# A change to a kernel

A Trainium2 kernel in raw Bass. Each change is traced through the code before it is run; then its result is given, and at the end why.

## The inputs

From the reference program:

~~~python
kernel_name = 'mk_xattn_ffn_d4_seqx_r8_3784f4'
~~~

The reference program's inputs, by name, type and shape:

~~~text
x: float32 [8, 256, 128]
ctx_1024: float32 [8, 512, 128]
fside_BxS2_0: float32 [8, 512]
mask_Bx1xSxS2_ik0: int32 [8, 1, 256, 512]
mask_BxS2_bf1: bool [8, 512]
L0_ffn_router_w: float32 [16, 128]
L0_ffn_router_b: float32 [16]
L0_ffn_w1: float32 [512, 128]
L0_ffn_b1: float32 [512]
L0_ffn_w2: float32 [128, 512]
L0_ffn_b2: float32 [128]
L1_xattn_Wv: float32 [128, 128]
L1_xattn_Wk: float32 [128, 128]
L1_xattn_Wq: float32 [128, 128]
L1_xattn_Wo: float32 [128, 128]
L1_xattn_bo: float32 [128]
L1_ffn_norm1_w: float32 [128]
L1_ffn_w1: float32 [512, 128]
L1_ffn_act_scale: float32 [1]
L1_ffn_act_bias: float32 [1]
L1_ffn_norm2_w: float32 [512]
L1_ffn_w2: float32 [128, 512]
L2_xattn_Wq: float32 [1024, 128]
L2_xattn_Wkv: float32 [2048, 128]
L2_xattn_Wout: float32 [128, 1024]
L2_xattn_b_out: float32 [128]
L2_ffn_wqkv: float32 [2, 128, 1536]
L2_ffn_q_scale: float32 [2, 64]
L2_ffn_k_scale: float32 [2, 64]
L2_ffn_wo: float32 [2, 512, 128]
L2_ffn_ln_g: float32 [2, 128]
L2_ffn_ln_b: float32 [2, 128]
L2_ffn_w1: float32 [2, 128, 682]
L2_ffn_b1: float32 [2, 682]
L2_ffn_w2: float32 [2, 341, 128]
L2_ffn_b2: float32 [2, 128]
L3_xattn_wq: float32 [128, 128]
L3_xattn_bq: float32 [128]
L3_xattn_wk: float32 [128, 128]
L3_xattn_bk: float32 [128]
L3_xattn_wv: float32 [128, 128]
L3_xattn_bv: float32 [128]
L3_xattn_wo: float32 [128, 128]
L3_xattn_bo: float32 [128]
L3_ffn_clip_x: float32 [1]
L3_ffn_clip_down: float32 [1]
L3_ffn_w_gate: float32 [352, 128]
L3_ffn_w_up: float32 [352, 128]
L3_ffn_w_down: float32 [128, 352]
~~~

## The kernel

This version passes the check below. Parts that the changes do not touch are left out, as marked.

~~~python
import numpy as np
import concourse.bass as bass
from concourse import mybir
from contextlib import ExitStack
F32 = mybir.dt.float32
BF16 = mybir.dt.bfloat16
I32 = mybir.dt.int32
U8 = mybir.dt.uint8
ACT = mybir.ActivationFunctionType
ALU = mybir.AluOpType
AX = mybir.AxisListType
P = 128
# ... lines 13 to 27 left out
        self.before = 0
# ... lines 29 to 137 left out
    at = 0
# ... lines 139 to 318 left out
        at = first(at0 + f)
# ... lines 320 to 476 left out
def head_attention(m, tag, hd, wq, wk, wv, wo, bo, bq=None, bk=None, bv=None, mask=None, key_mask=None, key_bias=None):
# ... lines 478 to 491 left out
    DEEP, RING = (4, 2) if small else (2, 4)
# ... lines 493 to 499 left out
    after = {LAST: 1, SUMS: 2, OUT: 14 if small else 9}
    after.update({SPREAD + n: 3 + DEEP + n for n in range(OUT - SPREAD)})
# ... lines 502 to 508 left out
    assert max(after[f] for f in range(Q, V)) < UNITS - DEEP and max(after[f] for f in range(GROUP)) < UNITS - 1
    with ExitStack() as ctx:
# ... lines 511 to 526 left out
        probs = [sb(f"probs{n}", [P, KV]) for n in range(2 * DEEP)]
        minus_s = [sb(f"minus_s{n}", [P, KV]) for n in range(2 * DEEP)]
# ... lines 529 to 568 left out
        ring = Ring([psum(m, ctx, f"ring{n}_{tag}", [P, 512]) for n in range(RING)], m.filled, m.drained, PER,
                    lead=TURNS + (TURNS if small else 0) + GROUP - Q)
        T0 = 1 if small else 0
        s_ps = [psum(m, ctx, f"s_ps{n}_{tag}", [P, KV]) for n in range(DEEP)]
# ... lines 573 to 577 left out
        turn = lambda i, u, f: (i, u, order.index(f))
# ... lines 579 to 581 left out
        def bank_before(b_i, u, c):
            g = c // (G * TPB) - 2
            return turn(b_i, u, GROUP + g) if g >= 0 else turn(b_i, u, LAST) if g == -1 else turn(*last_turn(b_i, u), GROUP + NG + g)
# ... lines 585 to 591 left out
        with nc.Block() as block:
            @block.sync
            def _(sp):
# ... lines 595 to 648 left out
                with sp.Fori(0, PAIRS) as i:
                    for u in range(2):
                        if small:
                            sp.wait_ge(*ring.full(*turn(i, u, GROUP)))
# ... lines 653 to 667 left out
            def _(pool):
# ... lines 669 to 712 left out
                with pool.Fori(0, PAIRS) as i:
                    for u in range(2):
                        split_inv(2 * i + u)
                        if small:
                            pool.wait_ge(*ring.empty(*turn(i, u, K)))
# ... lines 718 to 721 left out
            def _(dve):
# ... lines 723 to 746 left out
                def drain(i, u, f, at):
                    if SPREAD <= f < OUT:
                        if f == SPREAD:
                            dve.wait_ge(*(ring.empty(*turn(i, u, LAST)) if i is not PAIRS else ring.empty(PAIRS, 0, LAST)))
# ... lines 751 to 779 left out
                def maximum(i, u, n):
# ... lines 781 to 784 left out
                    dve.tensor_tensor_reduce(out=minus_s[n % (2 * DEEP)][:], in0=s_ps[n % DEEP][:], in1=added(u, n), scale=-1.0, scalar=3e38,
# ... lines 786 to 790 left out
                for n in range(DEEP):
                    maximum(0, 0, n)
                with dve.Fori(0, PAIRS) as i:
                    for u in range(2):
                        b = 2 * i + u
                        for n in range(DEEP, UNITS + DEEP):
                            c = n - DEEP
# ... lines 798 to 805 left out
                            for f in due[c]:
                                drain(i, u, f, turn(i, u, f))
# ... lines 808 to 813 left out
            def _(act):
# ... lines 815 to 859 left out
                def exponential(i, u, n):
                    h, j = divmod(n, TPB)
                    act.wait_ge(*m.max_ready.after(UNITS * (2 * i + u) + n + 1))
                    act.activation(probs[n % (2 * DEEP)][:], minus_s[n % (2 * DEEP)][:], ACT.Exp, bias=nmax[:, u, n:n + 1], scale=-1.0,
                                   accum_out=sums[:, u, j, h:h + 1]).then_inc(m.probs_ready.sem, 1)
                for n in range(DEEP):
                    exponential(0, 0, n)
                with act.Fori(0, PAIRS) as i:
                    for u in range(2):
                        b = 2 * i + u
                        for n in range(DEEP, UNITS + DEEP):
                            c = n - DEEP + 1
# ... lines 872 to 877 left out
                            for f in due[n - DEEP]:
                                drain(i, u, f, turn(i, u, f))
# ... lines 880 to 882 left out
            def _(pe):
# ... lines 884 to 949 left out
                def scores(i, u, n):
                    h, j = divmod(n, TPB)
                    out = s_ps[n % DEEP][:]
# ... lines 953 to 983 left out
                for f in range(max(0, TURNS - RING), TURNS):
# ... lines 985 to 987 left out
                for f in range(max(V, GROUP - RING), GROUP):
                    pe.wait_ge(*ring.empty(*prepared(f)))
                for n in range(DEEP):
# ... lines 991 to 993 left out
                with pe.Fori(0, PAIRS) as i:
                    for u in range(2):
                        b = 2 * i + u
                        for n in range(UNITS):
                            if n + DEEP == UNITS:
                                for f in range(max(Q, V - RING), V):
                                    pe.wait_ge(*ring.empty(*turn(i, u, f)))
                            pe.wait_ge(*m.max_ready.after(UNITS * b + n + 1))
                            scores(*ahead(i, u, n + DEEP))
                            pe.wait_ge(*m.probs_ready.after(UNITS * b + n + 1))
                            pe.wait_ge(*m.unit_copied[n % 2].after(UNITS // 2 * b + n // 2))
                            for c in range(CPB):
                                ins = pe.transpose(t_ps[n % 2][:, c * P:(c + 1) * P], probs[n % (2 * DEEP)][:, c * P:(c + 1) * P],
                                                   k["ident"])
                            ins.then_inc(m.turned.sem, 1)
                            for f, half in steps[n]:
                                if in_halves(f):
                                    group_outputs(i, u, f, turn(i, u, f), [half])
                                else:
                                    fill(i, u, f, turn(i, u, f))
                        for f in range(max(V, GROUP - 4), GROUP):
                            pe.wait_ge(*ring.empty(*turn(i, u, f)))
# ... lines 1016 to 1020 left out
        for s, n in ((m.loaded, 16 * NLOAD), (m.step, NSTEP), (m.ready_made, 1), (m.qk_loaded, 16 * NQK), (m.zeroed, NFIRST + NLATER), (m.streamed[0], per_load * (PAIRS + 1)),
# ... lines 1022 to 1025 left out
                     (m.scores_ready, UNITS * B + DEEP), (m.max_ready, UNITS * B + DEEP), (m.probs_ready, UNITS * B + DEEP), (m.turned, UNITS * B + (bv is not None)),
# ... lines 1027 to 1180 left out
                    act.activation(rows, rows, ACT.Square).then_inc(m.h_squared.sem, 1)
                    act.wait_ge(*m.h_squared.after(i + 1))
                    act.sem_inc(m.passed.sem, 1)
                    act.activation(rows, rows, ACT.Identity, scale=gain[:, 0:1], bias=offset[:, 0:1]).then_inc(m.squared_affine.sem, 1)
                    act.wait_ge(*m.squared_affine.after(i + 1))
                    act.sem_inc(m.passed.sem, 1)
                    for j in range(TS):
                        act.activation(junk[:, j, :], h[:, bass.ds(TS * i + j, 1), :].rearrange("p t n -> p (t n)"), ACT.Square,
                                       accum_out=ss[1][:, bass.ds(TS * i + j, 1)]).then_inc(m.squares_summed.sem, 1)
                def copy_turned(i):
                    for u in range(2):
                        act.wait_ge(*m.turned.after(2 * i + u + 1))
                        act.activation(hqT[:, bass.ds(TS * i + 2 * u, 2), :].rearrange("p t n -> p (t n)"), t_ps[u][:].bitcast(BF16), ACT.Copy)\
                            .then_inc(m.turned_copied.sem, 1)
                looped(act, square_hidden, copy_turned)
            @block.tensor
            def _(pe):
                pe.wait_ge(*m.ready_made.after(1))
                pe.matmul(w_ps[:], k["ones"], wsum[:], start=True, stop=True).then_inc(m.max_spread.sem, 1)
                pe.wait_ge(*m.x_quantised.after(1))
                for u in range(2):
                    for j in range(NT // 2):
                        ins = pe.transpose(t_ps[u][:].bitcast(BF16)[:, j * P:(j + 1) * P], xq[:, u * NT // 2 + j, :], k["ident_bf"])
                    ins.then_inc(m.x_turned.sem, 1)
                pe.wait_ge(*m.ready_made.after(2))
                pe.wait_ge(*m.turned_copied.after(2))
                def hidden(i):
                    for j in range(TS):
                        if not isinstance(i, int):
                            pe.wait_ge(*m.act_step.after(TS * (i - 1) + j + 1))
                        pe.matmul(h_ps[j][:], xqT[:, bass.ds((TS * i + j) * P, P)], wq[:, 0, :], start=True, stop=True)\
                            .then_inc(m.scores_ready.sem, 1)
                def output(i):
                    pe.wait_ge(*m.x_quantised.after(i + 2))
                    for u in range(2):
                        pe.wait_ge(*m.turned_copied.after(2 * i + u + 1))
                        for j in range(2):
                            for c in range(HC):
                                ins = pe.transpose(t_ps[u][:].bitcast(BF16)[:, (j * HC + c) * P:(j * HC + c + 1) * P],
                                                   hq[:, bass.ds(TS * i + 2 * u + j, 1), c * P:(c + 1) * P].rearrange("p t n -> p (t n)"),
                                                   k["ident_bf"])
                        ins.then_inc(m.turned.sem, 1)
                    pe.wait_ge(*m.x_updated.after(i))
                    for u in range(2):
                        pe.wait_ge(*m.turned_copied.after(2 * i + u + 3))
                        for j in range(2):
                            t = 2 * u + j
                            for c in range(HC):
                                ins = pe.matmul(y_ps[:, t * D:(t + 1) * D],
                                                hqT[:, bass.ds(TS * i + t, 1), c * P:(c + 1) * P].rearrange("p t n -> p (t n)"),
                                                wq[:, 1, c * D:(c + 1) * D], start=(c == 0), stop=(c == HC - 1))
                    ins.then_inc(m.pv_done.sem, 1)
                looped(pe, hidden, output)
        norm.close(1)
        for s, n in ((m.loaded, 96), (m.ready_made, 2), (m.max_spread, 1), (m.step, SETUP + 6 + NT + ROW_STEPS * STEPS),
                     (m.squares_ready, 1 + STEPS), (m.powers_ready, 1 + STEPS), (m.scales_ready, 1 + STEPS), (m.act_step, NT),
                     (m.squares_summed, 2 * NT), (m.h_squared, STEPS), (m.squared_affine, STEPS), (m.scores_ready, NT),
                     (m.x_quantised, 1 + STEPS), (m.x_turned, 2), (m.turned, 2 * STEPS), (m.turned_copied, 2 + 2 * STEPS),
                     (m.pv_done, STEPS), (m.x_updated, STEPS)):
            s.before += n
def shift_tokens(m, pe, dve, act, ring, first, hb):
    x, k = m.x, m.consts
    half, tiles = D // 2, NT // 2
    if dve is not None:
        dve.tensor_copy(hb[:, :, 0:half], x[:, :, 0:half]).then_inc(m.unshifted.sem, 1)
    for w in range(2):
        at = first(w)
        bank = ring.bank(*at[1:])[:].rearrange("p (t e) -> p t e", e=half)
        if pe is not None:
            pe.wait_ge(*ring.free(*at))
            pe.matmul(bank, k["shift"], x[:, tiles * w:tiles * (w + 1), half:D], start=True, stop=False)
            pe.matmul(bank[:, 1:tiles:2, :], k["last"], x[:, tiles * w:tiles * (w + 1):2, half:D], start=False, stop=True)\
                .then_inc(ring.fills(*at[1:]), 1)
        if act is not None:
            act.wait_ge(*ring.full(*at))
            act.activation(hb[:, tiles * w:tiles * (w + 1), half:D], bank, ACT.Copy).then_inc(ring.drains(*at[1:]), 1)
def local_attention(m, layer):
    nc, d, x, k = m.nc, m.dram, m.x, m.consts
    NH, HD = 8, 64
    INNER = NH * HD
# ... lines 1261 to 1267 stand in the diff
    LAST = V + TPB
    SUMS = LAST + 1
    SPREAD = SUMS + 1
    OUT = SPREAD + NG // 2
    GROUP = OUT + 1
    PER = GROUP + NG - 1
    after = {QK: 1, QK + 1: 1, QK + 2: 2, QK + 3: 3, LAST: 1, SUMS: 2, TURN: 2, TURN + 1: 3, TURN + 2: 3, TURN + 3: 4, SPREAD: 5,
             SPREAD + 1: 5, V: 6, V + 1: 6, OUT: 7}
    after.update({GROUP + g: 2 * g + 3 for g in range(NG - 1)})
    order = sorted(range(PER), key=lambda f: (after[f], f < GROUP, f))
    due = [[f for f in order if after[f] == n] for n in range(NH)]
    SHIFTS, TURNS = 2, NT // 4
    AHEAD_OF_LOOP = [(0, f) for f in range(LAST)] + [(1, f) for f in range(QK, TURN)]
    CHAIN = 3 * TPB
    with ExitStack() as ctx:
        sb = lambda name, shape, dt=F32: sbuf(m, ctx, f"{name}_l2a{layer}", shape, dt)
        wqkv = sb("wqkv", [P, 3 * INNER])
        wo = sb("wo", [P, NG, D])
        scales = sb("scales", [P, 2, HD])
        ta, tb = sb("ta", [P, 2, TPB, HD]), sb("tb", [P, 2, TPB, HD])
        hb = sb("hb", [P, NT, D])
        hT = sb("hT", [P, (B + 3) * S])
        hs = [sb(f"hs{u}", [P, S]) for u in range(2)]
        qk = sb("qk", [P, TPB, 2, NH, HD])
        sq = sb("sq", [P, TPB, 2 * INNER])
        ss = sb("ss", [P, TPB, 2 * NH])
        ssc, rn = sb("ssc", [P, TPB * 2 * NH]), sb("rn", [P, TPB * 2 * NH])
        own, other = sb("own", [P, TPB, 2, NH, HD]), sb("other", [P, TPB, 2, NH, HD])
        q = [sb(f"q{u}", [P, NH, S]) for u in range(2)]
        kT = [sb(f"kT{u}", [P, NG, S]) for u in range(2)]
        v = [sb(f"v{u}", [P, TPB, INNER]) for u in range(2)]
        nmax = sb("nmax", [P, 2, NH * TPB])
        sums = sb("sums", [P, 2, TPB, NH])
        inv, inv_rest, nothing = [sb(n, [P, TPB * NH]) for n in ("inv", "inv_rest", "nothing")]
        inv_parts = sb("inv_parts", [P, TPB, 3, HEADS], BF16)
        invT = sb("invT", [P, S], BF16)
        minus_s = [sb(f"minus_s{n}", [P, BAND]) for n in range(2 * DEEP)]
        probs = [sb(f"probs{n}", [P, BAND]) for n in range(2 * DEEP)]
        pT = [sb(f"pT{n}", [P, 2, 3, P]) for n in range(2)]
        o = [sb(f"o{u}", [P, NG, S]) for u in range(2)]
        ring = Ring([psum(m, ctx, f"ring{n}_l2a{layer}", [P, 512]) for n in range(RING)], m.filled, m.drained, PER,
                    lead=SHIFTS + TURNS + len(AHEAD_OF_LOOP))
        s_ps = [psum(m, ctx, f"s_ps{n}_l2a{layer}", [P, 512]) for n in range(DEEP)]
        t_ps = [psum(m, ctx, f"t_ps{n}_l2a{layer}", [P, 512]) for n in range(2)]
        first = lambda f: (0, 0, f - ring.lead)
        prepared = lambda b, f: first(SHIFTS + TURNS + AHEAD_OF_LOOP.index((b, f)))
        turn = lambda i, u, f: (i, u, order.index(f))
        last_turn = lambda i, u: (i - 1 + u, 1 - u)
        ahead = lambda i, u, n: (i, u, n) if n < NH else (i + u, 1 - u, n - NH)
        def group_before(i, u, g):
            return turn(i, u, GROUP + g - 2) if g >= 2 else turn(i, u, LAST) if g == 1 else turn(*last_turn(i, u), GROUP + NG + g - 2)
        with nc.Block() as block:
            @block.sync
            def _(sp):
                for dst, src in ((wqkv[:], d["L2_ffn_wqkv"][layer]),
                                 (wo[:], d["L2_ffn_wo"][layer].rearrange("(g p) n -> p g n", p=P)),
                                 (scales[:, 0, :], d["L2_ffn_q_scale"][layer].partition_broadcast(P)),
                                 (scales[:, 1, :], d["L2_ffn_k_scale"][layer].partition_broadcast(P))):
                    sp.dma_start(dst, src).then_inc(m.loaded.sem, 16)
                sp.wait_ge(*m.loaded.after(64))
            @block.gpsimd
            def _(pool):
                zeros = [hT[:, B * S:], o[1][:], nothing[:], inv_parts[:], invT[:]] + [t[:] for t in q]
                for t in zeros:
                    pool.memset(t, 0.0).then_inc(m.zeroed.sem, 1)
                pool.memset(sums[:, 1], 1.0).then_inc(m.zeroed.sem, 1)
                pool.wait_ge(*m.ready_made.after(6))
                pool.sem_inc(m.passed.sem, 1)
                pool.wait_ge(*m.zeroed.after(8))
                pool.sem_inc(m.passed.sem, 1)
                def split_inv(b):
                    part = lambda r: inv_parts[:, :, r, 0:NH]
                    heads = lambda t: t[:].rearrange("p (t h) -> p t h", h=NH)
                    pool.wait_ge(*m.sums_inverted.after(b + 1))
                    pool.tensor_tensor(part(0), heads(inv), heads(nothing), ALU.add).then_inc(m.inv_step.sem, 1)
                    pool.wait_ge(*m.inv_step.after(3 * b + 1))
                    pool.tensor_tensor(heads(inv_rest), heads(inv), part(0), ALU.subtract).then_inc(m.inv_step.sem, 1)
                    pool.wait_ge(*m.inv_step.after(3 * b + 2))
                    pool.tensor_tensor(part(1), heads(inv_rest), heads(nothing), ALU.add).then_inc(m.inv_step.sem, 1)
                    pool.wait_ge(*m.inv_step.after(3 * b + 3))
# ... lines 1348 to 1364 left out
                with pool.Fori(0, PAIRS) as i:
                    for u in range(2):
                        split_inv(2 * i + u)
                        rotate(2 * i + u + 2, lambda f: turn(i, u, f))
                split_inv(B)
            @block.vector
            def _(dve):
# ... lines 1372 to 1375 left out
                    fa = k[a].rearrange("p (t e) -> p t e", e=HD)
                    fb = k[bb].rearrange("p (t e) -> p t e", e=HD)
                    dve.tensor_tensor(ta[:, w], fa, sc(0, HD), ALU.mult).then_inc(m.ready_made.sem, 1)
                    dve.tensor_tensor(tb[:, w, :, 0:32], fb[:, :, 0:32], sc(32, 32), ALU.mult).then_inc(m.ready_made.sem, 1)
                    dve.tensor_tensor(tb[:, w, :, 32:64], fb[:, :, 32:64], sc(0, 32), ALU.mult).then_inc(m.ready_made.sem, 1)
                dve.wait_ge(*m.ready_made.after(6))
                dve.wait_ge(*m.zeroed.after(8))
                dve.sem_inc(m.passed.sem, 1)
                def sum_squares(b, j):
                    dve.wait_ge(*m.h_squared.after(TPB * b + j + 1))
                    dve.tensor_reduce(ss[:, j, :], sq[:, j].rearrange("p (h e) -> p h e", e=HD), AX.X, ALU.add)\
                        .then_inc(m.step.sem, 1)
                    if j == TPB - 1:
                        dve.wait_ge(*m.step.after(CHAIN * b + 2 * TPB - 1))
                        dve.tensor_scalar(ssc[:], ss[:].rearrange("p t h -> p (t h)"), 1e-24, None, ALU.max)\
                            .then_inc(m.squares_ready.sem, 1)
                def own_part(b, j, at):
                    if not isinstance(b, int):
                        dve.wait_ge(*ring.full(*at(TURN + 2 * j + 1)))
                    elif b > 0:
                        dve.wait_ge(*ring.full(*prepared(b - 1, TURN + 2 * j + 1)))
                    dve.wait_ge(*ring.empty(*at(QK + 2 * j + 1)))
                    dve.tensor_tensor(own[:, j], qk[:, j], ta[:, :, j, :].unsqueeze(2).to_broadcast([P, 2, NH, HD]), ALU.mult)\
                        .then_inc(m.step.sem, 1)
                def normalise(b, j):
                    if j == 0:
                        dve.wait_ge(*m.step.after(CHAIN * b + 2 * TPB))
                    dve.wait_ge(*m.rotated.after(4 * TPB * b + 4 * (j + 1)))
                    flat = lambda t: t[:, j].rearrange("p w h e -> p (w h e)")
                    dve.tensor_tensor(flat(own), flat(own), flat(other), ALU.add).then_inc(m.step.sem, 1)
                    dve.wait_ge(*m.step.after(CHAIN * b + 2 * TPB + j + 1))
                    dve.wait_ge(*m.powers_ready.after(b + 1))
                    heads = own[:, j].rearrange("p w h e -> p (w h) e")
                    dve.tensor_tensor(heads, heads, rn[:, j * 2 * NH:(j + 1) * 2 * NH].unsqueeze(2).to_broadcast([P, 2 * NH, HD]),
                                      ALU.mult).then_inc(m.normed.sem, 1)
                def drain(i, u, f, at):
                    if SPREAD <= f < OUT:
                        if f == SPREAD:
                            dve.wait_ge(*(ring.empty(*turn(i, u, LAST)) if i is not PAIRS else ring.empty(PAIRS, 0, 0)))
                        dve.wait_ge(*ring.full(*at))
                        g = 2 * (f - SPREAD)
                        og = o[1 - u][:, g:g + 2, :].rearrange("p g t -> p (g t)")
                        dve.tensor_tensor(og, ring.bank(*at[1:])[:], og, ALU.mult).then_inc(ring.drains(*at[1:]), 1)
                    if f == OUT:
                        dve.wait_ge(*ring.full(*at))
                        rows = m.y_padded[:, bass.ds(TPB * (2 * i + u), TPB), :]
                        dve.tensor_tensor(rows, ring.bank(*at[1:])[:, 0:TPB * D].rearrange("p (t d) -> p t d", d=D), rows, ALU.add)\
                            .then_inc(ring.drains(*at[1:]), 1)
                def invert_sums(b, u):
                    dve.wait_ge(*m.probs_ready.after(TPB * NH * b))
                    dve.wait_ge(*m.inv_split.after(b))
                    dve.reciprocal(inv[:], sums[:, 1 - u].rearrange("p t h -> p (t h)")).then_inc(m.sums_inverted.sem, 1)
                for b in range(2):
                    at = lambda f: prepared(b, f)
                    for j in range(TPB):
                        sum_squares(b, j)
                        own_part(b, j, at)
                    if b == 0:
                        dve.memset(v[1][:], 0.0).then_inc(m.zeroed.sem, 1)
                        dve.memset(pT[(NG - 1) % 2][:], 0.0).then_inc(m.zeroed.sem, 1)
                        for j in range(TPB):
                            normalise(b, j)
                def maxima(i, u, n):
                    dve.wait_ge(*m.scores_ready.after(NH * (2 * i + u) + n + 1))
                    dve.sem_inc(m.passed.sem, 1)
                    for j, cols in enumerate(TILES):
                        dve.tensor_tensor_reduce(out=minus_s[n % (2 * DEEP)][:, cols], in0=s_ps[n % DEEP][:, cols], in1=k["band"][:, cols],
                                                 scale=-1.0, scalar=3e38, op0=ALU.add, op1=ALU.min,
                                                 accum_out=nmax[:, u, TPB * n + j:TPB * n + j + 1]).then_inc(m.max_ready.sem, 1)
                for n in range(DEEP):
                    maxima(0, 0, n)
                with dve.Fori(0, PAIRS) as i:
                    for u in range(2):
                        b = 2 * i + u
                        at = lambda f: turn(i, u, f)
                        for n in range(DEEP, NH + DEEP):
                            c = n - DEEP
                            maxima(*ahead(i, u, n))
                            if c % 2 == 0:
                                dve.wait_ge(*ring.full(*group_before(i, u, c // 2)))
                            dve.wait_ge(*m.turned.after(NH * b + c + 1))
                            dve.tensor_copy(pT[c // 2 % 2][:, c % 2].rearrange("p c t -> p (c t)"), t_ps[c % 2][:, 0:BAND])\
                                .then_inc(m.turned_copied.sem, 1)
                            for f in due[c]:
                                drain(i, u, f, turn(i, u, f))
                            if c == 0:
# ... lines 1462 to 1474 stand in the diff
                    drain(PAIRS, 0, f, (PAIRS, 0, n))
            @block.scalar
            def _(act):
                shift_tokens(m, None, None, act, ring, first, hb)
                def square(b, j, at):
                    for w in range(2):
                        act.wait_ge(*ring.empty(*at(QK + 2 * j + w)))
                    act.activation(sq[:, j], qk[:, j].rearrange("p w h e -> p (w h e)"), ACT.Square).then_inc(m.h_squared.sem, 1)
                def drain(i, u, f, at):
                    if QK <= f < TURN:
                        j, w = divmod(f - QK, 2)
                        act.wait_ge(*ring.full(*at))
                        act.activation(qk[:, j, w].rearrange("p h e -> p (h e)"), ring.bank(*at[1:])[:], ACT.Copy)\
                            .then_inc(ring.drains(*at[1:]), 1)
                    if TURN <= f < V and (f - TURN) % 2 == 0:
                        cols = slice((f - TURN) // 2 * P, ((f - TURN) // 2 + 1) * P)
                        act.wait_ge(*ring.full(*at))
                        bank = ring.bank(*at[1:])[:].rearrange("p (g t) -> p g t", t=P)
                        act.activation(q[1 - u][0:HD, 0:NH:2, cols], bank[0:HD], ACT.Copy)
                        act.activation(q[1 - u][HD:P, 1:NH:2, cols], bank[HD:P], ACT.Copy).then_inc(ring.drains(*at[1:]), 1)
                    if TURN <= f < V and (f - TURN) % 2:
                        j = (f - TURN) // 2
                        act.wait_ge(*ring.full(*at))
                        act.activation(kT[1 - u][:, :, j * P:(j + 1) * P], ring.bank(*at[1:])[:].rearrange("p (g t) -> p g t", t=P), ACT.Copy)\
                            .then_inc(ring.drains(*at[1:]), 1)
                    if V <= f < LAST:
                        act.wait_ge(*ring.full(*at))
                        act.activation(v[1 - u][:, f - V, :], ring.bank(*at[1:])[:], ACT.Copy).then_inc(ring.drains(*at[1:]), 1)
                    if f == SUMS:
                        act.wait_ge(*ring.full(*at))
                        act.activation(invT[0:3 * HEADS, :], ring.bank(*at[1:])[0:3 * HEADS, 0:S], ACT.Copy).then_inc(ring.drains(*at[1:]), 1)
                    if f == LAST or f >= GROUP:
                        act.wait_ge(*ring.full(*at))
                        act.activation(o[1 - u][:, NG - 1, :] if f == LAST else o[u][:, f - GROUP, :], ring.bank(*at[1:])[:, 0:S], ACT.Copy).then_inc(ring.drains(*at[1:]), 1)
                for f in range(TURNS):
                    at = first(SHIFTS + f)
                    act.wait_ge(*ring.full(*at))
                    act.activation(hT[:, f * 512:(f + 1) * 512], ring.bank(*at[1:])[:], ACT.Copy).then_inc(ring.drains(*at[1:]), 1)
                act.wait_ge(*m.zeroed.after(8))
                for f in range(TURNS):
                    act.wait_ge(*ring.empty(*first(SHIFTS + f)))
                for b in (1, 2):
                    act.activation(hs[b % 2][:], hT[:, b * S:(b + 1) * S], ACT.Copy).then_inc(m.h_moved.sem, 1)
                for b, f in AHEAD_OF_LOOP:
                    drain(-1, 1, f, prepared(b, f))
                    if f in (QK + 1, QK + 3):
                        square(b, (f - QK) // 2, lambda f: prepared(b, f))
                def exponentials(i, u, n):
                    for j, cols in enumerate(TILES):
                        act.wait_ge(*m.max_ready.after(TPB * (NH * (2 * i + u) + n) + j + 1))
                        act.activation(probs[n % (2 * DEEP)][:, cols], minus_s[n % (2 * DEEP)][:, cols], ACT.Exp,
                                       bias=nmax[:, u, TPB * n + j:TPB * n + j + 1], scale=-1.0,
                                       accum_out=sums[:, u, j, n:n + 1]).then_inc(m.probs_ready.sem, 1)
                for n in range(DEEP):
                    exponentials(0, 0, n)
                with act.Fori(0, PAIRS) as i:
                    for u in range(2):
                        b = 2 * i + u
                        for n in range(DEEP, NH + DEEP):
# ... lines 1534 to 1541 stand in the diff
                for n, f in enumerate(range(LAST, GROUP)):
                    drain(PAIRS, 0, f, (PAIRS, 0, n))
            @block.tensor
            def _(pe):
                shift_tokens(m, pe, None, None, ring, first, hb)
                pe.wait_ge(*m.unshifted.after(1))
                for f in range(SHIFTS):
                    pe.wait_ge(*ring.empty(*first(f)))
                for f in range(TURNS):
                    at = first(SHIFTS + f)
                    pe.wait_ge(*ring.free(*at))
                    for j in range(4):
                        ins = pe.transpose(ring.bank(*at[1:])[:, j * P:(j + 1) * P], hb[:, 4 * f + j, :], k["ident"])
                    ins.then_inc(ring.fills(*at[1:]), 1)
                pe.wait_ge(*m.loaded.after(64))
                for f in range(TURNS):
                    pe.wait_ge(*ring.empty(*first(SHIFTS + f)))
                pe.wait_ge(*m.zeroed.after(8))
                def fill(i, u, f, at, ahead=None):
                    b = 2 * i + u
                    bank = ring.bank(*at[1:])
                    if f < TURN:
                        j, w = divmod(f - QK, 2)
                        if ahead is None and f == QK:
                            pe.wait_ge(*m.h_moved.after(b + 2))
                        pe.wait_ge(*ring.free(*at))
                        tokens = hs[u][:, j * P:(j + 1) * P] if ahead is None else hT[:, (TPB * ahead + j) * P:(TPB * ahead + j + 1) * P]
                        ins = pe.matmul(bank[:], tokens, wqkv[:, w * INNER:(w + 1) * INNER], start=True, stop=True)
                    elif f < V:
                        j, w = divmod(f - TURN, 2)
                        pe.wait_ge(*m.normed.after(TPB * (b + 1) + j + 1))
                        pe.wait_ge(*ring.free(*at))
                        for g in range(NG):
                            ins = pe.transpose(bank[:, g * P:(g + 1) * P], own[:, j, w, 2 * g:2 * g + 2, :].rearrange("p h e -> p (h e)"),
                                               k["ident"])
                    elif f < LAST:
                        j = f - V
                        pe.wait_ge(*ring.free(*at))
                        tokens = hs[1 - u][:, j * P:(j + 1) * P] if ahead is None else hT[:, (TPB * ahead + j) * P:(TPB * ahead + j + 1) * P]
                        ins = pe.matmul(bank[:], tokens, wqkv[:, 2 * INNER:], start=True, stop=True)
                    elif f == SUMS:
                        pe.wait_ge(*m.inv_split.after(b + 1))
                        pe.wait_ge(*ring.free(*at))
                        for j in range(TPB):
                            ins = pe.matmul(bank[0:3 * HEADS, j * P:(j + 1) * P], inv_parts[:, j].rearrange("p r h -> p (r h)"), k["ident_bf"],
                                            start=True, stop=True)
                    elif SPREAD <= f < OUT:
                        if f == SPREAD:
                            pe.wait_ge(*(ring.empty(*turn(i, u, SUMS)) if i is not PAIRS else ring.empty(PAIRS, 0, SUMS - LAST)))
                        pe.wait_ge(*ring.free(*at))
                        for t in range(2):
                            g = 2 * (f - SPREAD) + t
                            ins = pe.matmul(bank[:, t * S:(t + 1) * S], k["spread2_bf"][:, g * P:(g + 1) * P], invT[:], start=True, stop=True)
                    elif f == OUT:
                        pe.wait_ge(*ring.free(*at))
                        pe.wait_ge(*(ring.empty(*turn(i, u, OUT - 1)) if i is not PAIRS else ring.empty(PAIRS, 0, OUT - 1 - LAST)))
                        for j in range(TPB):
                            for g in range(NG):
                                ins = pe.matmul(bank[:, j * D:(j + 1) * D], o[1 - u][:, g, j * P:(j + 1) * P], wo[:, g, :], start=(g == 0),
                                                stop=(g == NG - 1))
                    else:
                        of, g = (1 - u, NG - 1) if f == LAST else (u, f - GROUP)
                        pe.wait_ge(*m.turned_copied.after(NH * b + (0 if f == LAST else 2 * (g + 1))))
                        pe.wait_ge(*ring.free(*at))
                        for c in range(TPB):
                            for hh in range(2):
                                rows = slice(HD * hh, HD * (hh + 1))
                                vc = v[of][:, c, (2 * g + hh) * HD:(2 * g + hh + 1) * HD]
                                if c == 0:
                                    ins = pe.matmul(bank[rows, 0:S], vc, pT[g % 2][:, hh, 0:2, :].rearrange("p c t -> p (c t)"),
                                                    start=True, stop=False)
                                else:
                                    ins = pe.matmul(bank[rows, P:S], vc, pT[g % 2][:, hh, 2, :], start=False, stop=True)
                    ins.then_inc(ring.fills(*at[1:]), 1)
                def scores(i, u, n):
                    out = s_ps[n % DEEP]
                    pe.matmul(out[:, 0:P], q[u][:, n, 0:P], kT[u][:, n // 2, 0:P], start=True, stop=True)
                    pe.matmul(out[:, P:BAND], q[u][:, n, P:S], kT[u][:, n // 2, :], start=True, stop=True)\
                        .then_inc(m.scores_ready.sem, 1)
                for b, f in AHEAD_OF_LOOP:
# ... lines 1622 to 1624 left out
                for n in range(DEEP):
                    scores(0, 0, n)
                pe.wait_ge(*m.zeroed.after(10))
                with pe.Fori(0, PAIRS) as i:
                    for u in range(2):
                        b = 2 * i + u
                        for n in range(NH):
                            if n + DEEP == NH:
                                for f in range(TURN, V):
                                    pe.wait_ge(*ring.empty(*turn(i, u, f)))
                            pe.wait_ge(*m.max_ready.after(TPB * (NH * b + n + 1)))
                            scores(*ahead(i, u, n + DEEP))
                            pe.wait_ge(*m.probs_ready.after(TPB * (NH * b + n + 1)))
                            pe.wait_ge(*m.turned_copied.after(NH * b + n - 1))
                            for c in range(3):
                                ins = pe.transpose(t_ps[n % 2][:, c * P:(c + 1) * P], probs[n % (2 * DEEP)][:, c * P:(c + 1) * P], k["ident"])
                            ins.then_inc(m.turned.sem, 1)
                            for f in due[n]:
                                fill(i, u, f, turn(i, u, f))
                        for f in range(V, LAST):
                            pe.wait_ge(*ring.empty(*turn(i, u, f)))
# ... lines 1646 to 1648 left out
        for s, n in ((m.loaded, 64), (m.ready_made, 6), (m.step, CHAIN * (B + 2) - TPB), (m.inv_step, 3 * (B + 1)), (m.inv_split, B + 1), (m.unshifted, 1), (m.zeroed, 10), (m.h_moved, B + 2),
                     (m.h_squared, TPB * (B + 2)), (m.rotated, 4 * TPB * (B + 2)), (m.squares_ready, B + 2), (m.powers_ready, B + 2),
                     (m.normed, TPB * (B + 1)), (m.scores_ready, NH * B + DEEP), (m.max_ready, TPB * (NH * B + DEEP)),
                     (m.probs_ready, TPB * (NH * B + DEEP)), (m.turned, NH * B), (m.turned_copied, NH * B), (m.sums_inverted, B + 1)):
# ... lines 1653 to 2110 left out
~~~

## The check

Each version is built for the chip and then run in the instruction-level simulator with its race detector on. The run must end, and the outputs must be finite and agree with the reference within bounds. A version can fail by a data race, a semaphore race, a deadlock, NaN or inf, wrong values, a read of memory that it has not written, or a refusal by the build. The simulator fills memory that was never written with NaN and refuses most reads of bytes that still belong to an earlier tile.

## Change 1, to the kernel above

~~~diff
--- before.py
+++ after.py
@@ -1261,7 +1261,7 @@
     NG = NH // 2
     BAND = 3 * P
     TILES = (slice(0, P), slice(P, BAND))
-    DEEP, RING = 2, 4
+    DEEP, RING = 4, 2
     QK = 0
     TURN = QK + 2 * TPB
     V = TURN + 2 * TPB
@@ -1462,13 +1462,13 @@
                                 invert_sums(b, u)
                             if c < TPB:
                                 normalise(b + 1, c)
-                            if n == 5:
+                            if c == 3:
                                 sum_squares(b + 2, 0)
-                            if n == 6:
+                            if c == 4:
                                 own_part(b + 2, 0, at)
-                            if n == 7:
+                            if c == 5:
                                 sum_squares(b + 2, 1)
-                            if n == 8:
+                            if c == 6:
                                 own_part(b + 2, 1, at)
                 invert_sums(B, 0)
                 for n, f in enumerate(range(LAST, GROUP)):
@@ -1534,8 +1534,8 @@
                             exponentials(*ahead(i, u, n))
                             for f in due[n - DEEP]:
                                 drain(i, u, f, turn(i, u, f))
-                            if n in (4, 6):
-                                square(b + 2, (n - 4) // 2, lambda f: turn(i, u, f))
+                            if n - DEEP in (2, 4):
+                                square(b + 2, (n - DEEP - 2) // 2, lambda f: turn(i, u, f))
                         act.wait_ge(*ring.full(*turn(i, u, V + TPB - 1)))
                         act.sem_inc(m.passed.sem, 1)
                         act.activation(hs[1 - u][:], hT[:, bass.ds((b + 3) * S, S)], ACT.Copy).then_inc(m.h_moved.sem, 1)
~~~

### Trace

1. The diff, in order.
   - `DEEP, RING = 4, 2` in `local_attention`: 4 `s_ps` banks instead of 2, 2 ring banks instead of 4, 8 `minus_s` and 8 `probs` tiles instead of 4 each. The indices `n % DEEP` and `n % (2 * DEEP)` change, as do all loops `range(DEEP, NH + DEEP)`, `ahead`, and the PE test `n + DEEP == NH`.
   - DVE: four tests move from `n == 5..8` to `c == 3..6`. They touch `sq`, `ss`, `own` and the semaphores `step`, `squares_ready`.
   - ACT: the `square` test moves from `n in (4, 6)` to `n - DEEP in (2, 4)`. It touches `sq`, `qk`, `h_squared`.
   - `after`, `order`, `due` and `group_before` are not in the diff.

2. Sizes. The ring bank view in `shift_tokens` fills 512 columns with NT/2 tiles of D/2, so NT·D = 2048. The transposes put a tile into 128 partitions, which fits D = 128 and NT = 16. TPB is 2, since TILES and `hs` split S into P-wide parts, so S = 256. NH = 8 and NG = 4. PSUM before: 4 + 2 + 2 = 8 banks of [P, 512] F32, 2 KiB each. After: 2 + 4 + 2 = 8. The Trainium skill's PSUM page gives 8 banks per partition, so the space holds. SBUF grows by 8 tiles of 384·4 = 1536 bytes, 12,288 bytes. The printed tiles of this scope come to roughly 126,000 bytes before that, about 138,000 after. The constants outside the scope are left out, so no full total can be formed, but nothing printed points to the limit.

3. DVE hunk. With the old DEEP of 2, n = 5, 6, 7, 8 meant c = 3, 4, 5, 6. The new tests name exactly those c. The chain on `m.step` keeps its order: two `normalise` adds at c = 0, 1, then `sum_squares` at 3, `own_part` at 4, and again at 5 and 6. This hunk keeps the schedule relative to c.

4. ACT hunk. Old n = 4, 6 meant n − 2 = 2, 4; the new index `(n - DEEP - 2) // 2` gives 0 and 1. `square(b + 2, 0)` at 2 needs QK and QK+1, which `after` puts at 1; `square(b + 2, 1)` at 4 needs QK+2 at 2 and QK+3 at 3. Each is drained earlier on ACT's own stream, so the `ring.empty` waits can be met.

5. Score banks with DEEP 4. Before `scores(*ahead(i, u, n + DEEP))` PE waits on `m.max_ready.after(TPB * (NH * b + n + 1))`. For n = 0 that is 2, both maxima of unit 0; then unit 4 overwrites `s_ps[0]`. For n = 3, value 8, then unit 7 overwrites `s_ps[3]`. DVE's read is thus complete before the rewrite. For `probs`, unit n + 8 reuses the tile of unit n. ACT reaches unit n + 8 through DVE's `max_ready` for it, which comes after scores of n + 8, issued four PE trips after transpose n; DVE has also passed `m.turned` for n by then. That closes.

6. Ring numbering. LAST = 10, SUMS = 11, SPREAD = 12, OUT = 14, GROUP = 15, PER = 18, with QK = 0..3, TURN = 4..7, V = 8, 9. The lists `due` are:
   - 1: [0, 1, 10]
   - 2: [2, 4, 11]
   - 3: [15, 3, 5, 6]
   - 4: [7]
   - 5: [16, 12, 13]
   - 6: [8, 9]
   - 7: [17, 14]
   
   So TURN+3, fill 7, is in `due[4]`, at position 10 of `order`.

7. Could two ring banks stall PE in trips 1 to 3? At n = 1, fills 0 and 1 take both banks and fill 10 needs fill 0 drained. ACT drains fill 0 at its c = 1 after `exponentials` of unit 5, which needs maxima of unit 5, which needs scores of unit 5. PE issues those at n = 1 before its fills. At n = 3, fill 3 needs fill 11 drained by ACT at c = 2, after unit 6, whose scores were issued at n = 2. DVE's wait at c = 2, `group_before` with g = 1, is LAST, filled at n = 1. No cycle in these trips.

8. Next, the other place that depends on DEEP. PE's loop reads:
   `if n + DEEP == NH:` / `for f in range(TURN, V):` / `pe.wait_ge(*ring.empty(*turn(i, u, f)))`.
   It guards the first score of the next batch, which reads `q[1 - u]` and `kT[1 - u]`. With DEEP = 2 it fired at n = 6, after all of `due[2]`, `due[3]`, `due[4]`. With DEEP = 4 it fires at n = 4, at the head of that trip. Is every fill 4..7 of this turn issued on PE before then?
   - Fill 4: n = 2. Yes.
   - Fills 5 and 6: n = 3. Yes.
   - Fill 7: `due[4]`, issued at the foot of trip n = 4, in `for f in due[n]: fill(...)`. No.

9. Does `ring.empty(*turn(i, u, 7))` really wait for the drain of that very fill? Ring's methods are left out, but the uses fix the meaning: `own_part` waits `ring.empty(*at(QK + 2 * j + 1))` before reading the `qk` that ACT's drain of that fill writes, and the prologue waits `ring.empty` of each fill in TURNS before reading `hT`. So it is met only once fill 7 has been drained.

10. The drain of 7 is ACT's, at `due[4]`: `act.wait_ge(*ring.full(*at))`, then the copy to `kT[1 - u]`, which increments `ring.drains`. `ring.full` for it comes only from PE's `ins.then_inc(ring.fills(*at[1:]), 1)` in `fill`. PE stands before that instruction on its own stream, waiting for the drain. No other engine issues a printed fill, and each engine runs its own instruction stream, as the Trainium skill's overview page states. Nor can another drain on the bank supply the count: later positions 12, 14, ... are filled by PE after this wait as well.

11. First occurrence: i = 0, u = 0, n = 4. Before it ACT also stalls, since `exponentials` of unit 8 at its c = 4 needs scores(0, 1, 0), which PE would issue after the same wait. DVE stalls at c = 4 in `maxima` for unit 8. All three stop. The sibling `head_attention` asserts `max(after[f] for f in range(Q, V)) < UNITS - DEEP`; here the same relation would be 4 < 8 − 4, which is false.

12. Forecast. The hunks that re-base n on c are faithful, and banks and `probs` reuse close in steps 2 to 5. The prologue lines around the ahead-of-loop fills are left out and give no verdict. The cycle of steps 8 to 10 sits in the first trip of the loop, on every schedule: PE waits for the drain of a fill that it has yet to issue. The expected first failure is a deadlock.

Verdict before the run: it deadlocks (chance of passing: 3 in 100).

### Result

The version deadlocked.

~~~text
DeadlockException: Deadlock detected!
simulate(): machine quiescent with 8 timeline(s) still parked — deadlock:
  Core 0: DVE waits for PE, PE waits for ACT, ACT waits for DVE.
  The program has branches, so an instruction said to be still to come may never run.
  Core 0: DVE is stuck at I-7726 (EventSemaphore, just before kernel.py:1442): scores_ready (Sem126) is 562 and must be >= 563. PE I-8544 (Matmult, kernel.py:1619) adds 1 on each pass of its loop, and PE is stuck in that loop at I-14998; 106 more instructions would add to it.
  Core 0: PE is stuck at I-14998 (FusedRegOps, just before kernel.py:1618): bank0_drained (Sem115) is 144 and must be >= 145. ACT I-8118 (Activation, kernel.py:1487) adds 1 on each pass of its loop, and ACT is stuck in that loop at I-8185; 73 more instructions would add to it.
  Core 0: ACT is stuck at I-8185 (Activation, kernel.py:1525): max_ready (Sem127) is 554 and must be >= 555. DVE I-15330 (ISA, kernel.py:1442) adds 1 on each pass of its loop, and DVE is stuck in that loop at I-7726; 139 more instructions would add to it.
  Core 0: PL is stuck at I-7489 (TensorTensor, kernel.py:1362): squares_ready (Sem142) is 9 and must be >= 10. DVE I-7771 (TensorScalarPtr, kernel.py:1390) would add 1, but comes 26 instructions after I-7726, where DVE is stuck; 5 more instructions would add to it.
  ... the rest is left out
~~~

## Trying a fix

Steps 8 to 10 found it. PE at I-14998 wants `bank0_drained` 145 and has 144, the drain of fill TURN + 3; ACT lacks `max_ready` 555, DVE `scores_ready` 563. A repair must issue that fill before trip 4, without delaying the scores.

~~~diff
--- before.py
+++ after.py
@@ -1272,5 +1272,5 @@
     GROUP = OUT + 1
     PER = GROUP + NG - 1
-    after = {QK: 1, QK + 1: 1, QK + 2: 2, QK + 3: 3, LAST: 1, SUMS: 2, TURN: 2, TURN + 1: 3, TURN + 2: 3, TURN + 3: 4, SPREAD: 5,
+    after = {QK: 1, QK + 1: 1, QK + 2: 2, QK + 3: 3, LAST: 1, SUMS: 2, TURN: 2, TURN + 1: 3, TURN + 2: 3, TURN + 3: 3, SPREAD: 5,
              SPREAD + 1: 5, V: 6, V + 1: 6, OUT: 7}
     after.update({GROUP + g: 2 * g + 3 for g in range(NG - 1)})
~~~

`due[3]` becomes [15, 3, 5, 6, 7] and `order` is unchanged, so no ring position moves. Fill 7 needs `normed` from DVE trip 1; ACT drains all five after unit 7, whose scores PE issues before these fills. Two banks therefore suffice, and the trip 4 wait can be met. Later trips also close on the printed lines. What remains is a hazard in the left-out rotate or prologue lines, which seems unlikely. Chance of passing: 90 in 100.

The patched version passed the check.

The run confirms that `TURN + 3: 3` cures the deadlock with `DEEP, RING = 4, 2` kept; the patched version was not run on a chip. It gives up only the spread of fills: trip 3 now issues five, trip 4 none. "A repair must issue that fill before trip 4" is slightly too narrow: the head of trip 4, ahead of the guard, would also do, but only if ACT's drain of that fill moved too. ACT drains `due[4]` after `exponentials` of unit 8, which needs scores that PE issues after the guard, so moving the fill alone would leave a deadlock. The patch moves both, since PE and ACT read the same `due`. `local_attention` could take the sibling's assertion.

## Why change 1 failed

The rule comes from the code: an engine may not wait for a drain whose fill it issues later on its own stream. Before the change the guard stood at trip 6, two trips after the last fill it names. A chip would hang too (not run): the Trainium skill's PSUM and TensorE pages have MATMULs start in program order, with only LDWEIGHTS pulled ahead.

The trace in hindsight. The forecast was right. One reason in step 2 is false: `TILES` cuts the 3P-wide `BAND` into P and 2P columns, not S into P-wide parts; TPB = 2 still holds, since the two `TILES` entries of a unit make up the TPB counts of `max_ready`. Steps 8 to 10 decided it, and they hold. Recounted: position 10 in `order`, PER = 18, the eight-bank PSUM sum, 12,288 added bytes and about 126,000 printed bytes before the change all hold. Step 9 inferred `ring.empty` from its uses, since Ring is left out; the message, and the pass of the patched version, agree with it. The doubt about the left-out prologue is settled for the simulator, since the patched version ran through it with the new depths. The message does not print which pass stuck, so step 11's first trip rests on the code.

To carry over. When a lookahead depth changes in a software pipeline, recompute the trip at which each depth-dependent wait fires and check that every fill it waits for is issued on that engine before the wait, and that the draining engine can reach the drain without work that is issued only after the wait. Here, with fills issued at the foot of a trip and the guard at its head, that needs the largest `after` of fills TURN to V - 1 to be below NH - DEEP, the relation that `head_attention` asserts for its own fills.
